# A change to a kernel

A Trainium2 kernel in raw Bass. Each change is traced through the code before it is run; then its result is given, and at the end why.

## The inputs

From the reference program:

~~~python
kernel_name = 'mk_adaln_d1_jaxref_r8_c58ec4'
~~~

The reference program's inputs, by name, type and shape:

~~~text
L0_attn_x: float32 [8, 512, 128]
L0_attn_wq: float32 [1024, 128]
L0_attn_wk: float32 [1024, 128]
L0_attn_wv: float32 [1024, 128]
L0_attn_wo: float32 [128, 1024]
L0_ffn_g_shared: float32 [128]
L0_ffn_W1_s: float32 [2, 128, 512]
L0_ffn_b1_s: float32 [2, 512]
L0_ffn_W2_s: float32 [2, 512, 128]
L0_ffn_b2_s: float32 [2, 128]
L0_ffn_g_routed: float32 [128]
L0_ffn_W1_r: float32 [8, 128, 512]
L0_ffn_b1_r: float32 [8, 512]
L0_ffn_W2_r: float32 [8, 512, 128]
L0_ffn_b2_r: float32 [8, 128]
L0_ffn_centroids: float32 [128, 8]
L0_c: float32 [8, 128]
L0_wmod: float32 [128, 768]
~~~

## The kernel

This version passes the check below. Parts that the changes do not touch are left out, as marked.

~~~python
from contextlib import ExitStack
import concourse.bass as bass
from concourse import mybir
F32 = mybir.dt.float32
F32R = mybir.dt.float32r
ACT = mybir.ActivationFunctionType
ALU = mybir.AluOpType
AX = mybir.AxisListType
ds = bass.ds
P = 128
BATCH, SEQ, C = 8, 512, 128
HEADS, DH = 16, 64
CHUNKS = HEADS
GT = SEQ // HEADS
NPOS = GT * CHUNKS
QUADS = BATCH * SEQ // P
GQ = P // GT
QB = SEQ // P
IT = NPOS // P
KQ = GQ * IT
PAIR = 2
KN = PAIR * KQ
GN = PAIR * GQ
E_S, E_R, HID = 2, 8, 512
E = E_S + E_R
HT = HID // P
EPS_LN = 1e-5
EPS_RMS = float(2.0 ** -23)
NEG = -1.0
TOPK = 2
RING_S, RING_T, RING_P = 2, 2, 4
STEPS = QUADS // PAIR
T_LAG = 3
Q_AT, K_AT, V_AT = (4, 11), (0, 8), 0
Y_AT = 10
RING_G, RING_O = 4, 3
class Count:
    def __init__(self, eng, n):
        self.eng, self.n = eng, n
    def __call__(self, sem, per, count):
        if isinstance(self.n, int):
            if self.n * per + count > 0:
                self.eng.wait_ge(sem, self.n * per + count)
        else:
            self.eng.wait_ge(sem, self.n * per + count)
def chain(eng, sem):
    seen = [0]
    def link(ins):
        seen[0] += 1
        ins.then_inc(sem, 1)
        eng.wait_ge(sem, seen[0])
    return link
def prepare(nc, t, dram):
    with ExitStack() as ctx:
        sem = lambda name: ctx.enter_context(nc.semaphore(name))
        sb = lambda name, shape, dt=F32: ctx.enter_context(nc.sbuf_tensor(name, shape, dt))
# ... lines 57 to 67 left out
        pmod = ctx.enter_context(nc.psum_tensor("pmod", [P, 2, 512], F32))
        pT = ctx.enter_context(nc.psum_tensor("pT", [P, 2, 512], F32))
        pm = ctx.enter_context(nc.psum_tensor("pm", [P, 2, BATCH], F32))
        block = ctx.enter_context(nc.Block())
        @block.sync
        def _(sp):
            sp.dma_start(cT[:], dram["cT"]).then_inc(loaded_c, 16)
            sp.dma_start(wmod[:], dram["wmod"]).then_inc(loaded_c, 16)
            sp.dma_start(t["x"][:], dram["x"].rearrange("(q p) c -> p q c", p=P)).then_inc(loaded_x, 16)
            for name in ("wq", "wk", "wv", "wo"):
                sp.dma_start(t[name][:], dram[name + "T"]).then_inc(loaded_w, 16)
            sp.wait_ge(loaded_w, 4 * 16)
            sp.wait_ge(loaded_x, 16)
        @block.gpsimd
        def _(pool):
            link = chain(pool, pchain)
            link(pool.memset(t["ident"][:], 0.0))
            pool.affine_select(out=t["ident"][:], in_=t["ident"][:], compare_op=ALU.not_equal, fill=1.0,
                               base=0, pattern=[[-1, P]], channel_multiplier=1).then_inc(ident_ready, 1)
            link(pool.memset(t["hT"][:, QUADS:QUADS + 2, :], 0.0))
        @block.scalar
        def _(act):
            act.wait_ge(loaded_c, 32)
            act.activation(ec[:], cT[:], ACT.Exp, scale=NEG).then_inc(exp_c, 1)
            for b in range(BATCH):
                act.wait_ge(modB_done, b + 1)
                act.activation(t["modB"][:, :, b, :], pmod[:, b % 2, :].rearrange("p (k c) -> p k c", c=C),
                               ACT.Copy).then_inc(modB_copied, 1)
            act.wait_ge(var_ready, 1)
            act.activation(t["rstd"][:], t["var"][:], ACT.Sqrt).then_inc(std_ready, 1)
        @block.tensor
        def _(pe):
            pe.wait_ge(silu_ready, 1)
            for k in range(2):
                mm = pe.matmul(pm[:, k, :], wmod[:, k * C:(k + 1) * C], sc[:], start=True, stop=True)
            mm.then_inc(modT_done, 1)
            pe.wait_ge(silu_ready, 2)
            for b in range(BATCH):
                if b >= 2:
                    pe.wait_ge(modB_copied, b - 1)
                pe.matmul(pmod[:, b % 2, :], scB[:, b, :], wmod[:, 2 * C:6 * C], start=True,
                          stop=True).then_inc(modB_done, 1)
            pe.wait_ge(ident_ready, 1)
            for b in range(BATCH):
                pe.wait_ge(z_ready, b + 1)
                if b >= 2:
                    pe.wait_ge(hT_ready, b - 1)
                for q in range(QB):
                    mm = pe.transpose(pT[:, b % 2, q * P:(q + 1) * P], z[:, b % 2, q, :], t["ident"][:])
                mm.then_inc(zT_done, 1)
        @block.vector
        def _(dve):
# ... lines 120 to 127 left out
            layernorm_stats(dve, link, t)
            dve.tensor_scalar(t["var"][:], t["var"][:], EPS_LN, None, ALU.add).then_inc(var_ready, 1)
            dve.wait_ge(modT_done, 1)
            link(dve.tensor_copy(t["saT"][:], pm[:, 0, :]))
# ... lines 132 to 134 left out
            for b in range(BATCH + 1):
                if b < BATCH:
                    if b >= 2:
                        dve.wait_ge(zT_done, b - 1)
                    for q in range(QB):
                        k = b * QB + q
                        ins = dve.tensor_scalar(z[:, b % 2, q, :], t["x"][:, k, :], t["mean"][:, k:k + 1],
                                                t["rstd"][:, k:k + 1], ALU.subtract, ALU.mult)
                    ins.then_inc(z_ready, 1)
                if b >= 1:
                    dve.wait_ge(zT_done, b)
                    dve.tensor_scalar(t["hT"][:, (b - 1) * QB:b * QB, :].rearrange("p q c -> p (q c)"),
                                      pT[:, (b - 1) % 2, :], t["caT"][:, b - 1:b], t["saT"][:, b - 1:b],
                                      ALU.mult, ALU.add).then_inc(hT_ready, 1)
            dve.wait_ge(loaded_w, 4 * 16)
            link(dve.tensor_scalar(t["wq"][:], t["wq"][:], float(DH) ** -0.5, None, ALU.mult))
# ... lines 151 to 162 left out
        ins = dve.bn_stats(st[:, q, :], t["x"][:, q, :])
# ... lines 164 to 173 left out
def attend(nc, t):
    with ExitStack() as ctx:
        sem = lambda name: ctx.enter_context(nc.semaphore(name))
        sb = lambda name, shape, dt=F32: ctx.enter_context(nc.sbuf_tensor(name, shape, dt))
        psum = lambda name, n: ctx.enter_context(nc.psum_tensor(name, [P, n, 512], F32))
        hq_ready, y_done, y_out = sem("hq_ready"), sem("y_done"), sem("y_out")
        q_done, k_done, v_done = sem("q_done"), sem("k_done"), sem("v_done")
        q_hi, k_hi, v_hi, ol_out = sem("q_hi"), sem("k_hi"), sem("v_hi"), sem("ol_out")
        q_lo, k_lo, v_lo = sem("q_lo"), sem("k_lo"), sem("v_lo")
        pv_done, o_out = sem("pv_done"), sem("o_out")
        s_done, max_done, exp_done, rden_done, p_scaled, t_done, t_hi, t_lo = map(
            sem, ("s_done", "max_done", "exp_done", "rden_done", "p_scaled", "t_done", "t_hi", "t_lo"))
        pool_turn, k_copied = sem("pool_turn"), sem("k_copied")
        hq = sb("hq", [P, 2, P])
        Q = sb("Q", [P, 2, GQ, NPOS], F32R)
        KH = sb("KH", [P, 2, GQ, NPOS], F32R)
        KL = sb("KL", [P, 2, GQ, NPOS], F32R)
        V = sb("V", [P, 2, GQ, IT, 2, DH], F32R)
        prob = sb("prob", [P, RING_P, NPOS])
        PH = sb("PH", [P, 2, IT, NPOS], F32R)
        PL = sb("PL", [P, 2, IT, NPOS], F32R)
        OL = sb("OL", [DH, NPOS])
        O = sb("O", [P, CHUNKS // 2, P])
        nmax, den, rden = (sb(name, [P, RING_P]) for name in ("nmax", "den", "rden"))
        ps_s, ps_t, ps_o, ps_q, ps_k, ps_vy = (
            psum("ps_s", RING_S), psum("ps_t", RING_T), psum("ps_o", 1), psum("ps_q", 1), psum("ps_k", 1),
            psum("ps_vy", 1))
        ps_v, ps_y = ps_vy[:, 0, 0:IT * DH], ps_vy[:, 0, IT * DH:IT * DH + C]
        hT, ident = t["hT"], t["ident"]
        def within(n, per, index):
            return not isinstance(n, int) or 0 <= n * per + index < STEPS * per
        def project(pe, n, k):
            cnt, g, kq = Count(pe, n), k // IT, k % KQ
            nxt, slot = 1 - (g // GQ) % 2, g % GQ
            for at, w, bank, low, parts, done in ((Q_AT, t["wq"], ps_q, q_lo, 2, q_done),
                                                  (K_AT, t["wk"], ps_k, k_lo, 2, k_done)):
                if kq not in at:
                    continue
                half = at.index(kq)
                f = 2 * (k // KQ) + half
                cnt(low, parts * 2 * PAIR, parts * (f + 2))
                if half == 0:
                    cnt(hq_ready, PAIR, k // KQ + 2)
                for c in range(4):
                    pair = 4 * half + c
                    mm = pe.matmul(bank[:, 0, c * P:(c + 1) * P], w[:, pair * P:(pair + 1) * P], hq[:, nxt, :],
                                   start=True, stop=True)
                mm.then_inc(done, 1)
            if k % IT == V_AT:
                cnt(v_lo, GN, g + GQ)
                if kq > Y_AT:
                    cnt(y_out, PAIR, k // KQ)
                cnt(hq_ready, PAIR, k // KQ + 2)
                wv = t["wv"][:].rearrange("p (a c d) -> p c a d", c=4, d=DH)
                for c in range(4):
                    mm = pe.matmul(ps_v[c * GT:(c + 1) * GT, :],
                                   hq[:, nxt, slot * GT:(slot + 1) * GT], wv[:, c], start=True, stop=True,
                                   tile_position=(0, c * GT))
                mm.then_inc(v_done, 1)
        def pe_tile(pe, n, k):
            cnt, g, i = Count(pe, n), k // IT, k % IT
            if within(n, KN, k):
                par, slot = (g // GQ) % 2, g % GQ
                if k % KQ == 0:
                    cnt(q_lo, 4 * PAIR, 4 * (k // KQ) + 4)
                    cnt(k_copied, 64 * PAIR, 64 * (k // KQ) + 64)
                cnt(exp_done, KN, k - RING_S + 1)
                for part in (KH, KL):
                    mm = pe.matmul(ps_s[:, k % RING_S, :], Q[:, par, slot, i * P:(i + 1) * P],
                                   part[:, par, slot, :], start=(part is KH), stop=(part is KL))
                mm.then_inc(s_done, 1)
                project(pe, n, k)
            kt = k - T_LAG
            if within(n, KN, kt):
                cnt(p_scaled, KN, kt + 1)
                cnt(t_lo, KN, kt - RING_T + 1)
                for a in range(IT):
                    mm = pe.transpose(ps_t[:, kt % RING_T, a * P:(a + 1) * P],
                                      prob[:, kt % RING_P, a * P:(a + 1) * P], ident[:])
                mm.then_inc(t_done, 1)
            if i in (0, 1):
                gt, a0 = g - 2, 2 * i
                if within(n, GN, gt):
                    if a0 == 0:
                        cnt(t_lo, KN, IT * (gt + 1))
                        cnt(v_lo, GN, gt + 1)
                        cnt(o_out, GN, gt)
                    par, slot = (gt // GQ) % 2, gt % GQ
                    for a in (a0, a0 + 1):
                        for part in (PH, PL):
                            mm = pe.matmul(ps_o[:, 0, :], V[:, par, slot, a].rearrange("p h d -> p (h d)"),
                                           part[:, gt % 2, a, :], start=(a == 0 and part is PH),
                                           stop=(a == IT - 1 and part is PL))
                    if a0:
                        mm.then_inc(pv_done, 1)
            qt = k // KQ - 1
            if k % KQ == Y_AT and within(n, PAIR, qt):
                cnt(o_out, GN, GQ * (qt + 1))
                live = within(n, KN, k)
                cnt(v_lo, GN, g + GQ + 1 if live else GQ)
                for c in range(CHUNKS // 2):
                    mm = pe.matmul(ps_y, O[:, c, :], t["wo"][:, c * C:(c + 1) * C], start=(c == 0),
                                   stop=(c == CHUNKS // 2 - 1))
                mm.then_inc(y_done, 1)
        def by_group(bank, rows):
            return bank[rows, 0, :].rearrange("p (c g t) -> p c g t", c=4, g=GQ)
        def into_groups(buf, rows, par, half, odd):
            v = buf[rows, par, :, :].rearrange("p g (c o t) -> p o c g t", o=2, t=GT)
            return v[:, odd, 4 * half:4 * half + 4]
        HALF = (slice(0, DH), slice(DH, P))
        def act_project(act, n, k):
            cnt, g, kq = Count(act, n), k // IT, k % KQ
            nxt, slot = 1 - (g // GQ) % 2, g % GQ
            if kq in Q_AT:
                half = Q_AT.index(kq)
                cnt(q_done, 2 * PAIR, 2 * (k // KQ) + half + 3)
                for odd in range(2):
                    act.activation(into_groups(Q, HALF[0], nxt, half, odd), by_group(ps_q, HALF[odd]),
                                   ACT.Copy).then_inc(q_hi, 1)
            for odd in range(2):
                if kq - odd in K_AT:
                    half = K_AT.index(kq - odd)
                    cnt(k_done, 2 * PAIR, 2 * (k // KQ) + half + 3)
                    act.activation(into_groups(KH, HALF[0], nxt, half, odd), by_group(ps_k, HALF[odd]),
                                   ACT.Copy).then_inc(k_hi, 1)
            if k % IT == V_AT:
                cnt(v_done, GN, g + GQ + 1)
                cnt(pv_done, GN, g - GQ + 1)
                act.activation(V[:, nxt, slot, :, 0, :], ps_v.rearrange("p (a d) -> p a d", d=DH),
                               ACT.Copy).then_inc(v_hi, 1)
        def act_tile(act, n, k):
            cnt, g, i = Count(act, n), k // IT, k % IT
            if within(n, KN, k):
                cnt(max_done, KN, k + 1)
                cnt(t_done, KN, k - RING_P + 1)
                r = k % RING_P
                act.activation(prob[:, r, :], ps_s[:, k % RING_S, :], ACT.Exp, bias=nmax[:, r:r + 1],
                               accum_out=den[:, r:r + 1]).then_inc(exp_done, 1)
                act_project(act, n, k)
            kt = k - T_LAG
            if within(n, KN, kt):
                gt, it = kt // IT, kt % IT
                cnt(t_done, KN, kt + 1)
                if it == 0:
                    cnt(pv_done, GN, gt - 1)
                act.activation(PH[:, gt % 2, :, it * P:(it + 1) * P],
                               ps_t[:, kt % RING_T, :].rearrange("p (a q) -> p a q", a=IT),
                               ACT.Copy).then_inc(t_hi, 1)
            gt = g - 2
            if i == 2 and within(n, GN, gt):
                cnt(pv_done, GN, gt + 1)
                act.activation(OL[:], ps_o[HALF[1], 0, :], ACT.Copy).then_inc(ol_out, 1)
            qt = k // KQ - 1
            if k % KQ == Y_AT + 1 and within(n, PAIR, qt):
                cnt(y_done, PAIR, qt + 1)
                act.activation(hT[:, ds(n * PAIR + qt, 1), :].rearrange("p q c -> p (q c)"), ps_y,
                               ACT.Copy).then_inc(y_out, 1)
        def dve_project(dve, n, k):
            cnt, g, kq = Count(dve, n), k // IT, k % KQ
            nxt, slot = 1 - (g // GQ) % 2, g % GQ
            for part in (1, 2):
                f = 2 * (k // KQ)
                if kq - part in Q_AT:
                    half, odd = Q_AT.index(kq - part), part - 1
                    cnt(q_hi, 4 * PAIR, 2 * (f + half + 2) + odd + 1)
                    dve.tensor_tensor(into_groups(Q, HALF[1], nxt, half, odd), by_group(ps_q, HALF[odd]),
                                      into_groups(Q, HALF[0], nxt, half, odd), ALU.subtract).then_inc(q_lo, 1)
                if kq - part in K_AT:
                    half, odd, rows = K_AT.index(kq - part), part - 1, HALF[0]
                    cnt(k_hi, 4 * PAIR, 2 * (f + half + 2) + odd + 1)
                    dve.tensor_tensor(into_groups(KL, rows, nxt, half, odd), by_group(ps_k, HALF[odd]),
                                      into_groups(KH, rows, nxt, half, odd), ALU.subtract).then_inc(k_lo, 1)
            if k % IT == V_AT + 1:
                cnt(v_hi, GN, g + GQ + 1)
                dve.tensor_tensor(V[:, nxt, slot, :, 1, :], ps_v.rearrange("p (a d) -> p a d", d=DH),
                                  V[:, nxt, slot, :, 0, :], ALU.subtract).then_inc(v_lo, 1)
        def dve_tile(dve, n, k):
            cnt, g, i = Count(dve, n), k // IT, k % IT
            if within(n, KN, k):
                cnt(s_done, KN, k + 1)
                dve.tensor_reduce(nmax[:, k % RING_P:k % RING_P + 1], ps_s[:, k % RING_S, :], AX.X, ALU.max,
                                  negate=True).then_inc(max_done, 1)
            gt = g - 2
            if i == 3 and within(n, GN, gt):
                slot = gt % GQ
                cnt(ol_out, GN, gt + 1)
                if slot == 0:
                    cnt(y_done, PAIR, gt // GQ)
                for odd in range(2):
                    v = "p (c o t) -> p o c t"
                    ins = dve.tensor_tensor(O[HALF[odd], :, slot * GT:(slot + 1) * GT],
                                            ps_o[HALF[0], 0, :].rearrange(v, o=2, t=GT)[:, odd],
                                            OL[:].rearrange(v, o=2, t=GT)[:, odd], ALU.add)
                ins.then_inc(o_out, 1)
            kt = k - T_LAG - 1
            if within(n, KN, kt):
                gt, it = kt // IT, kt % IT
                cnt(t_hi, KN, kt + 1)
                dve.tensor_tensor(PL[:, gt % 2, :, it * P:(it + 1) * P],
                                  ps_t[:, kt % RING_T, :].rearrange("p (a q) -> p a q", a=IT),
                                  PH[:, gt % 2, :, it * P:(it + 1) * P], ALU.subtract).then_inc(t_lo, 1)
            if within(n, KN, k):
                r = k % RING_P
                cnt(exp_done, KN, k + 1)
                dve.reciprocal(rden[:, r:r + 1], den[:, r:r + 1]).then_inc(rden_done, 1)
                dve_project(dve, n, k)
        def pool_tile(pool, n, k):
            cnt, r = Count(pool, n), k % RING_P
            cnt(rden_done, KN, k + 1)
            pool.sem_inc(pool_turn, 1)
            pool.tensor_scalar(prob[:, r, :], prob[:, r, :], rden[:, r:r + 1], 1.0, ALU.mult,
                               ALU.mult).then_inc(p_scaled, 1)
            if k % KQ == 1:
                quad = k // KQ
                cnt(v_done, GN, GQ * (quad + 1))
                pool.tensor_copy(hq[:, quad, :], hT[:, ds(n * PAIR + quad + 2, 1), :].rearrange("p q c -> p (q c)")
                                 ).then_inc(hq_ready, 1)
        def copy_keys(sp, n, quad):
            cnt, nxt = Count(sp, n), 1 - quad
            for half in range(2):
                for buf, ready in ((KH, k_hi), (KL, k_lo)):
                    cnt(ready, 4 * PAIR, 2 * (2 * quad + half + 3))
                    cols = slice(8 * half * GT, 8 * (half + 1) * GT)
                    sp.dma_start(buf[HALF[1], nxt, :, cols].bitcast(F32), buf[HALF[0], nxt, :, cols].bitcast(F32)).then_inc(k_copied, 16)
        def steps(eng, tile):
            for k in range(KN):
                tile(eng, 0, k)
            with eng.Fori(1, STEPS) as n:
                for k in range(KN):
                    tile(eng, n, k)
        block = ctx.enter_context(nc.Block())
        @block.sync
        def _(sp):
            copy_keys(sp, -1, 1)
            with sp.Fori(0, STEPS) as n:
                for quad in range(PAIR):
                    copy_keys(sp, n, quad)
            sp.wait_ge(k_copied, 64 * (QUADS + 1))
        @block.tensor
        def _(pe):
            for k in range(KQ, KN):
                project(pe, -1, k)
            steps(pe, pe_tile)
            for k in range(Y_AT + 3):
                pe_tile(pe, STEPS, k)
        @block.scalar
        def _(act):
            for k in range(KQ, KN):
                act_project(act, -1, k)
            steps(act, act_tile)
            for k in range(Y_AT + 3):
                act_tile(act, STEPS, k)
        @block.vector
        def _(dve):
            for k in range(KQ, KN):
                dve_project(dve, -1, k)
            steps(dve, dve_tile)
            for k in range(Y_AT + 3):
                dve_tile(dve, STEPS, k)
        @block.gpsimd
        def _(pool):
            for quad in range(2):
                pool.tensor_copy(hq[:, quad, :], hT[:, quad, :]).then_inc(hq_ready, 1)
            steps(pool, pool_tile)
def route(nc, t, dram):
    with ExitStack() as ctx:
        sem = lambda name: ctx.enter_context(nc.semaphore(name))
        sb = lambda name, shape, dt=F32: ctx.enter_context(nc.sbuf_tensor(name, shape, dt))
# ... lines 442 to 455 left out
        p_u = ctx.enter_context(nc.psum_tensor("p_u", [P, 2, 512], F32))
        p_n = ctx.enter_context(nc.psum_tensor("p_n", [P, 2, 512], F32))
        p_l = ctx.enter_context(nc.psum_tensor("p_l", [P, 2, 512], F32))
# ... lines 459 to 461 left out
        def _(sp):
            for name in ("cent", "g2"):
                sp.dma_start(t[name][:], dram[name]).then_inc(w_loaded, 16)
            for e in range(E_S):
                sp.dma_start(t["w1"][:, e, :], dram["w1s"][e]).then_inc(w1_loaded, 16)
                sp.dma_start(t["w2"][:, e, :, :], dram["w2s"][e].rearrange("(h p) c -> p h c", p=P)).then_inc(w_loaded, 16)
            for e in range(E_R):
                sp.dma_start(t["w1"][:, E_S + e, :], dram["w1r"][e]).then_inc(w1_loaded, 16)
                sp.dma_start(t["w2"][:, E_S + e, :, :], dram["w2r"][e].rearrange("(h p) c -> p h c", p=P)).then_inc(w_loaded, 16)
            sp.dma_start(t["b1"][:, 0:E_S * HT], dram["b1s"]).then_inc(w_loaded, 16)
            sp.dma_start(t["b1"][:, E_S * HT:], dram["b1r"]).then_inc(w_loaded, 16)
            sp.dma_start(t["b2"][0:E_S, :], dram["b2s"]).then_inc(w_loaded, 16)
            sp.dma_start(t["b2"][E_S:E, :], dram["b2r"]).then_inc(w_loaded, 16)
            sp.wait_ge(w_loaded, 16 * (6 + E))
        @block.gpsimd
        def _(pool):
            link = chain(pool, pchain)
            link(pool.memset(lower[:], 1.0))
            pool.affine_select(out=lower[:], in_=lower[:], compare_op=ALU.is_gt, fill=0.0, base=0,
                               pattern=[[1, E_R], [-1, E_R]], channel_multiplier=0).then_inc(lower_ready, 1)
        @block.scalar
        def _(act):
            act.wait_ge(var_ready, 1)
            act.activation(t["rstd"][:], t["var"][:], ACT.Sqrt).then_inc(std_ready, 1)
            for k in range(QUADS):
                if k % QB == 0:
                    act.wait_ge(u_ready, k // QB + 1)
                if k >= 2:
                    act.wait_ge(ms_ready, k - 1)
                act.activation(sq[:, k % 2, :], t["u"][:, k, :], ACT.Square, accum_out=ms[:, k:k + 1]).then_inc(ms_ready, 1)
            act.wait_ge(mse_ready, 1)
            act.activation(rr[:], rr[:], ACT.Sqrt).then_inc(rms_ready, 1)
            for b in range(BATCH + 1):
                if b < BATCH:
                    act.wait_ge(tr_done, b + 1)
                    if b >= 2:
                        act.wait_ge(logit_done, b - 1)
                    act.activation(uT[:, b % 2, :], p_u[:, b % 2, :], ACT.Copy).then_inc(uT_ready, 1)
                if b >= 1:
                    act.wait_ge(logit_done, b)
                    act.activation(logit[:, (b - 1) * QB:b * QB, :],
                                   p_l[:, (b - 1) % 2, 0:QB * E_R].rearrange("p (q e) -> p q e", e=E_R),
                                   ACT.Copy).then_inc(logit_ready, 1)
            act.wait_ge(logit_ready, BATCH)
            act.activation(logit[:], logit[:], ACT.Exp, scale=NEG).then_inc(expl, 1)
        @block.tensor
        def _(pe):
            pe.wait_ge(w_loaded, 16 * (6 + E))
            for b in range(BATCH + 1):
                if b < BATCH:
                    pe.wait_ge(un_ready, b + 1)
                    if b >= 2:
                        pe.wait_ge(uT_ready, b - 1)
                        pe.wait_ge(unT_ready, b - 1)
                    for q in range(QB):
                        pe.transpose(p_u[:, b % 2, q * P:(q + 1) * P], t["u"][:, b * QB + q, :], t["ident"][:])
                        mm = pe.transpose(p_n[:, b % 2, q * P:(q + 1) * P], un[:, b % 2, q, :], t["ident"][:])
                    mm.then_inc(tr_done, 1)
                if b >= 1:
                    pe.wait_ge(uT_ready, b)
                    if b >= 3:
                        pe.wait_ge(logit_ready, b - 2)
                    for q in range(QB):
                        mm = pe.matmul(p_l[:, (b - 1) % 2, q * E_R:(q + 1) * E_R], uT[:, (b - 1) % 2, q * P:(q + 1) * P],
                                       t["cent"][:], start=True, stop=True)
                    mm.then_inc(logit_done, 1)
        @block.vector
        def _(dve):
            link = chain(dve, dchain)
            def spread(k, b):
                return t["modB"][:, k, b, :].unsqueeze(1).to_broadcast([P, QB, C])
# ... lines 533 to 540 left out
            layernorm_stats(dve, link, t)
            dve.tensor_scalar(t["var"][:], t["var"][:], EPS_LN, None, ALU.add).then_inc(var_ready, 1)
            dve.wait_ge(std_ready, 1)
            link(dve.reciprocal(t["rstd"][:], t["rstd"][:]))
            for b in range(BATCH):
# ... lines 546 to 550 left out
                link(dve.tensor_tensor(t["u"][:, sl, :], z[:, b % 2, :, :], spread(2, b), ALU.mult))
                dve.tensor_tensor(t["u"][:, sl, :], t["u"][:, sl, :], spread(1, b), ALU.add).then_inc(u_ready, 1)
            dve.wait_ge(ms_ready, QUADS)
            dve.tensor_scalar(rr[:], ms[:], 1.0 / C, EPS_RMS, ALU.mult, ALU.add).then_inc(mse_ready, 1)
            dve.wait_ge(rms_ready, 1)
            link(dve.reciprocal(rr[:], rr[:]))
            for b in range(BATCH + 1):
                if b < BATCH:
                    if b >= 2:
                        dve.wait_ge(tr_done, b - 1)
                    for k in range(b * QB, (b + 1) * QB):
                        ins = dve.tensor_scalar(un[:, b % 2, k % QB, :], t["u"][:, k, :], rr[:, k:k + 1], None, ALU.mult)
                    ins.then_inc(un_ready, 1)
                if b >= 1:
                    dve.wait_ge(tr_done, b)
# ... lines 566 to 591 left out
def mix(nc, t, dram):
    with ExitStack() as ctx:
        sem = lambda name: ctx.enter_context(nc.semaphore(name))
        sb = lambda name, shape, dt=F32: ctx.enter_context(nc.sbuf_tensor(name, shape, dt))
# ... lines 596 to 598 left out
        G = sb("G", [P, RING_G, 512])
# ... lines 600 to 603 left out
        p_h = ctx.enter_context(nc.psum_tensor("p_h", [P, RING_G, 512], F32))
        p_o = ctx.enter_context(nc.psum_tensor("p_o", [P, RING_O, 512], F32))
        p_g = ctx.enter_context(nc.psum_tensor("p_g", [P, 512], F32))
        block = ctx.enter_context(nc.Block())
        units = [(e, h) for e in range(E) for h in range(HT)]
        U = len(units)
        SUMS = 1 + E_R
# ... lines 611 to 613 left out
        def _(pool):
            with pool.Fori(0, BATCH) as b:
                pool.wait_ge(gT_done, b + 1)
                pool.tensor_copy(gq[:], t["gate"][:, ds(b * QB, QB), :]).then_inc(gq_ready, 1)
        @block.tensor
        def _(pe):
            pe.sem_inc(w2_done, RING_G)
            pe.sem_inc(gT_done, 1)
            with pe.Fori(0, BATCH) as b:
                pe.wait_ge(gq_ready, b + 1)
                for q in range(QB):
                    mm = pe.transpose(p_g[0:E, q * P:(q + 1) * P], gq[:, q, :], t["ident"][:])
                mm.then_inc(gT_done, 1)
                def second(u):
                    e, h = units[u]
                    s = sum_of(e)
                    first = h == 0 and e in (0, *range(E_S, E))
                    if first:
                        pe.wait_ge(out_taken, b * SUMS + s + 1)
                    if u == 0:
                        pe.wait_ge(gT_ready, b + 1)
                        for q in range(QB):
                            pe.matmul(p_o[:, s % RING_O, q * P:(q + 1) * P], gT[:, q, :], t["b2"][:], start=(q == 0),
                                      stop=False, skip_group_check=True)
                    pe.wait_ge(g_ready, b * U + u + 1)
                    for q in range(QB):
                        mm = pe.matmul(p_o[:, s % RING_O, q * P:(q + 1) * P], G[:, u % RING_G, q * P:(q + 1) * P],
                                       t["w2"][:, e, h, :], start=(first and q == 0 and u > 0), stop=closes(u),
                                       skip_group_check=True)
                    mm.then_inc(w2_done, 1)
                for u in range(U + 1):
                    if u < U:
                        e, h = units[u]
                        pe.matmul(p_h[:, u % RING_G, :], t["w1"][:, e, h * P:(h + 1) * P],
                                  t["unT"][:, ds(b * 512, 512)], start=True, stop=True).then_inc(h_done, 1)
                    if u >= 1:
                        second(u - 1)
        @block.scalar
        def _(act):
            with act.Fori(0, BATCH) as b:
                for u in range(U):
                    act.wait_ge(w2_done, b * U + u + 1)
                    act.wait_ge(h_done, b * U + u + 1)
                    act.activation(G[:, u % RING_G, :], p_h[:, u % RING_G, :], ACT.Gelu,
                                   bias=t["b1"][:, u:u + 1]).then_inc(g_ready, 1)
        @block.vector
        def _(dve):
            dve.sem_inc(out_taken, RING_O)
            with dve.Fori(0, BATCH) as b:
                dve.wait_ge(gT_done, b + 2)
                dve.tensor_copy(gT[:].rearrange("e q p -> e (q p)"), p_g[0:E, :]).then_inc(gT_ready, 1)
                for s in range(SUMS):
                    last = (E_S + s) * HT
                    if s:
                        dve.wait_ge(acc_ready, b * SUMS + s)
                    dve.wait_ge(w2_done, b * U + last + RING_G)
                    bank = p_o[:, s % RING_O, :].rearrange("p (q c) -> p q c", c=C)
                    if s == 0:
                        ins = dve.tensor_tensor(acc[:], bank, t["u"][:, ds(b * QB, QB), :], ALU.add)
                    else:
                        for q in range(QB):
                            gate = t["gate"][:].rearrange("p q e -> p (q e)")[:, ds(b * (QB * E) + q * E + E_S + s - 1, 1)]
                            ins = dve.scalar_tensor_tensor(out=acc[:, q, :], in0=bank[:, q, :], scalar=gate,
                                                           in1=acc[:, q, :], op0=ALU.mult, op1=ALU.add)
                    ins.then_inc(acc_ready, 1)
                    dve.wait_ge(acc_ready, b * SUMS + s + 1)
                    dve.sem_inc(out_taken, 1)
                dve.wait_ge(stored, b * 16 + 16)
                dve.tensor_tensor(res[:], acc[:], t["modB"][:, 3, ds(b, 1), :].to_broadcast([P, QB, C]),
                                  ALU.mult).then_inc(res_ready, 1)
                dve.wait_ge(res_ready, b * 2 + 1)
                dve.tensor_tensor(res[:], res[:], t["x"][:, ds(b * QB, QB), :], ALU.add).then_inc(res_ready, 1)
        @block.sync
        def _(sp):
            sp.sem_inc(stored, 16)
            out = dram["out"].rearrange("(b q p) c -> b p q c", q=QB, p=P)
            with sp.Fori(0, BATCH) as b:
                sp.wait_ge(res_ready, b * 2 + 2)
                sp.dma_start(out[ds(b, 1)].rearrange("b p q c -> (b p) q c"), res[:]).then_inc(stored, 16)
            sp.wait_ge(stored, 16 * (BATCH + 1))
def program(nc, dram):
    with ExitStack() as ctx:
        t = {}
        def keep(name, shape, dt=F32):
            t[name] = ctx.enter_context(nc.sbuf_tensor("t_" + name, shape, dt))
# ... lines 699 to 707 left out
        with ExitStack() as first:
            for name in ("wq", "wk", "wv", "wo"):
                t[name] = first.enter_context(nc.sbuf_tensor("t_" + name, [P, CHUNKS * DH], F32))
# ... lines 711 to 723 left out
def kernel(L0_attn_x, L0_attn_wq, L0_attn_wk, L0_attn_wv, L0_attn_wo, L0_ffn_g_shared, L0_ffn_W1_s, L0_ffn_b1_s,
# ... lines 725 to 742 left out
    dram = {k[:-5]: nc.dram_tensor(k, v.shape, F32, kind="ExternalInput").ap() for k, v in arrays.items()}
    dram["out"] = nc.dram_tensor("out_dram", (BATCH * SEQ, C), F32, kind="ExternalOutput").ap()
# ... lines 745 to 748 left out
~~~

## The check

Each version is built for the chip and then run in the instruction-level simulator with its race detector on. The run must end, and the outputs must be finite and agree with the reference within bounds. A version can fail by a data race, a semaphore race, a deadlock, NaN or inf, wrong values, a read of memory that it has not written, or a refusal by the build. The simulator fills memory that was never written with NaN and refuses most reads of bytes that still belong to an earlier tile.

## Change 1, to the kernel above

~~~diff
--- before.py
+++ after.py
@@ -31,8 +31,10 @@
 RING_S, RING_T, RING_P = 2, 2, 4
 STEPS = QUADS // PAIR
 T_LAG = 3
-Q_AT, K_AT, V_AT = (4, 11), (0, 8), 0
-Y_AT = 10
+QK_AT, V_AT = (0, 4, 8, 12), (2, 5, 9, 11)
+Y_AT = (13, 15)
+PV_LAG = 10
+FN, PN = 4 * PAIR, GN // 2
 RING_G, RING_O = 4, 3
 class Count:
     def __init__(self, eng, n):
@@ -177,53 +179,48 @@
         sb = lambda name, shape, dt=F32: ctx.enter_context(nc.sbuf_tensor(name, shape, dt))
         psum = lambda name, n: ctx.enter_context(nc.psum_tensor(name, [P, n, 512], F32))
         hq_ready, y_done, y_out = sem("hq_ready"), sem("y_done"), sem("y_out")
-        q_done, k_done, v_done = sem("q_done"), sem("k_done"), sem("v_done")
-        q_hi, k_hi, v_hi, ol_out = sem("q_hi"), sem("k_hi"), sem("v_hi"), sem("ol_out")
-        q_lo, k_lo, v_lo = sem("q_lo"), sem("k_lo"), sem("v_lo")
-        pv_done, o_out = sem("pv_done"), sem("o_out")
-        s_done, max_done, exp_done, rden_done, p_scaled, t_done, t_hi, t_lo = map(
-            sem, ("s_done", "max_done", "exp_done", "rden_done", "p_scaled", "t_done", "t_hi", "t_lo"))
-        pool_turn, k_copied = sem("pool_turn"), sem("k_copied")
+        qk_done, part_hi, part_lo, k_copied = sem("qk_done"), sem("part_hi"), sem("part_lo"), sem("k_copied")
+        v_done, v_ready = sem("v_done"), sem("v_ready")
+        pv_done, o_dve, o_act = sem("pv_done"), sem("o_dve"), sem("o_act")
+        s_done, max_done, exp_done, rden_done, p_scaled, t_done, t_out = map(
+            sem, ("s_done", "max_done", "exp_done", "rden_done", "p_scaled", "t_done", "t_out"))
+        pool_turn = sem("pool_turn")
         hq = sb("hq", [P, 2, P])
         Q = sb("Q", [P, 2, GQ, NPOS], F32R)
         KH = sb("KH", [P, 2, GQ, NPOS], F32R)
         KL = sb("KL", [P, 2, GQ, NPOS], F32R)
-        V = sb("V", [P, 2, GQ, IT, 2, DH], F32R)
+        V = sb("V", [P, 2, GQ, IT, DH])
         prob = sb("prob", [P, RING_P, NPOS])
-        PH = sb("PH", [P, 2, IT, NPOS], F32R)
-        PL = sb("PL", [P, 2, IT, NPOS], F32R)
-        OL = sb("OL", [DH, NPOS])
+        PT = sb("PT", [P, GQ, IT, NPOS])
         O = sb("O", [P, CHUNKS // 2, P])
         nmax, den, rden = (sb(name, [P, RING_P]) for name in ("nmax", "den", "rden"))
-        ps_s, ps_t, ps_o, ps_q, ps_k, ps_vy = (
-            psum("ps_s", RING_S), psum("ps_t", RING_T), psum("ps_o", 1), psum("ps_q", 1), psum("ps_k", 1),
-            psum("ps_vy", 1))
+        ps_s, ps_t, ps_o, ps_qk, ps_vy = (
+            psum("ps_s", RING_S), psum("ps_t", RING_T), psum("ps_o", 2), psum("ps_qk", 1), psum("ps_vy", 1))
         ps_v, ps_y = ps_vy[:, 0, 0:IT * DH], ps_vy[:, 0, IT * DH:IT * DH + C]
         hT, ident = t["hT"], t["ident"]
+        HALF = (slice(0, DH), slice(DH, P))
         def within(n, per, index):
             return not isinstance(n, int) or 0 <= n * per + index < STEPS * per
+        def fill_of(k):
+            return 4 * (k // KQ + 1) + QK_AT.index(k % KQ)
         def project(pe, n, k):
-            cnt, g, kq = Count(pe, n), k // IT, k % KQ
-            nxt, slot = 1 - (g // GQ) % 2, g % GQ
-            for at, w, bank, low, parts, done in ((Q_AT, t["wq"], ps_q, q_lo, 2, q_done),
-                                                  (K_AT, t["wk"], ps_k, k_lo, 2, k_done)):
-                if kq not in at:
-                    continue
-                half = at.index(kq)
-                f = 2 * (k // KQ) + half
-                cnt(low, parts * 2 * PAIR, parts * (f + 2))
-                if half == 0:
-                    cnt(hq_ready, PAIR, k // KQ + 2)
+            cnt, quad, kq = Count(pe, n), k // KQ, k % KQ
+            nxt = 1 - quad
+            if kq in QK_AT:
+                f = QK_AT.index(kq)
+                w, half = (t["wk"], t["wq"])[f % 2], f // 2
+                cnt(part_lo, FN * 2, 2 * fill_of(k))
+                if f == 0:
+                    cnt(hq_ready, PAIR, quad + 2)
                 for c in range(4):
                     pair = 4 * half + c
-                    mm = pe.matmul(bank[:, 0, c * P:(c + 1) * P], w[:, pair * P:(pair + 1) * P], hq[:, nxt, :],
+                    mm = pe.matmul(ps_qk[:, 0, c * P:(c + 1) * P], w[:, pair * P:(pair + 1) * P], hq[:, nxt, :],
                                    start=True, stop=True)
-                mm.then_inc(done, 1)
-            if k % IT == V_AT:
-                cnt(v_lo, GN, g + GQ)
-                if kq > Y_AT:
-                    cnt(y_out, PAIR, k // KQ)
-                cnt(hq_ready, PAIR, k // KQ + 2)
+                mm.then_inc(qk_done, 1)
+            if kq in V_AT:
+                slot = V_AT.index(kq)
+                cnt(v_ready, GN, GQ * (quad + 1) + slot)
+                cnt(y_out, PAIR, quad - 1)
                 wv = t["wv"][:].rearrange("p (a c d) -> p c a d", c=4, d=DH)
                 for c in range(4):
                     mm = pe.matmul(ps_v[c * GT:(c + 1) * GT, :],
@@ -231,12 +228,12 @@
                                    tile_position=(0, c * GT))
                 mm.then_inc(v_done, 1)
         def pe_tile(pe, n, k):
-            cnt, g, i = Count(pe, n), k // IT, k % IT
+            cnt, kq = Count(pe, n), k % KQ
             if within(n, KN, k):
-                par, slot = (g // GQ) % 2, g % GQ
-                if k % KQ == 0:
-                    cnt(q_lo, 4 * PAIR, 4 * (k // KQ) + 4)
-                    cnt(k_copied, 64 * PAIR, 64 * (k // KQ) + 64)
+                par, slot, i = (k // KQ) % 2, kq // IT, k % IT
+                if kq == 0:
+                    cnt(part_lo, FN * 2, 8 * (k // KQ + 1))
+                    cnt(k_copied, 64 * PAIR, 64 * (k // KQ + 1))
                 cnt(exp_done, KN, k - RING_S + 1)
                 for part in (KH, KL):
                     mm = pe.matmul(ps_s[:, k % RING_S, :], Q[:, par, slot, i * P:(i + 1) * P],
@@ -246,63 +243,65 @@
             kt = k - T_LAG
             if within(n, KN, kt):
                 cnt(p_scaled, KN, kt + 1)
-                cnt(t_lo, KN, kt - RING_T + 1)
+                cnt(t_out, KN, kt - RING_T + 1)
                 for a in range(IT):
                     mm = pe.transpose(ps_t[:, kt % RING_T, a * P:(a + 1) * P],
                                       prob[:, kt % RING_P, a * P:(a + 1) * P], ident[:])
                 mm.then_inc(t_done, 1)
-            if i in (0, 1):
-                gt, a0 = g - 2, 2 * i
-                if within(n, GN, gt):
-                    if a0 == 0:
-                        cnt(t_lo, KN, IT * (gt + 1))
-                        cnt(v_lo, GN, gt + 1)
-                        cnt(o_out, GN, gt)
-                    par, slot = (gt // GQ) % 2, gt % GQ
-                    for a in (a0, a0 + 1):
-                        for part in (PH, PL):
-                            mm = pe.matmul(ps_o[:, 0, :], V[:, par, slot, a].rearrange("p h d -> p (h d)"),
-                                           part[:, gt % 2, a, :], start=(a == 0 and part is PH),
-                                           stop=(a == IT - 1 and part is PL))
-                    if a0:
-                        mm.then_inc(pv_done, 1)
+            p, j = (k - PV_LAG) // 8, (k - PV_LAG) % 8
+            if within(n, PN, p):
+                half, a = j // IT, j % IT
+                cols = slice(half * 256, half * 256 + 256)
+                if a == 0:
+                    cnt(t_out, KN, 8 * p + IT + 2 * (half + 1))
+                if j == 0:
+                    cnt(v_ready, GN, 2 * (p + 1))
+                    cnt(o_dve, 2 * PN, 2 * (p - 1))
+                    cnt(o_act, 2 * PN, 2 * (p - 1))
+                for m in range(2):
+                    g = 2 * p + m
+                    mm = pe.matmul(ps_o[HALF[m], p % 2, cols], V[:, (g // GQ) % 2, g % GQ, a, :],
+                                   PT[:, g % GQ, a, cols], start=(j == 0), stop=(a == IT - 1),
+                                   tile_position=(0, m * DH), skip_group_check=True)
+                if j == 7:
+                    mm.then_inc(pv_done, 1)
             qt = k // KQ - 1
-            if k % KQ == Y_AT and within(n, PAIR, qt):
-                cnt(o_out, GN, GQ * (qt + 1))
-                live = within(n, KN, k)
-                cnt(v_lo, GN, g + GQ + 1 if live else GQ)
-                for c in range(CHUNKS // 2):
+            if kq in Y_AT and within(n, PAIR, qt):
+                if kq == Y_AT[0]:
+                    cnt(o_dve, 2 * PN, 4 * (qt + 1))
+                    cnt(o_act, 2 * PN, 4 * (qt + 1))
+                    cnt(v_ready, GN, GQ * (qt + (3 if within(n, KN, k) else 2)))
+                y_part = Y_AT.index(kq)
+                for c in range(4 * y_part, 4 * y_part + 4):
                     mm = pe.matmul(ps_y, O[:, c, :], t["wo"][:, c * C:(c + 1) * C], start=(c == 0),
-                                   stop=(c == CHUNKS // 2 - 1))
-                mm.then_inc(y_done, 1)
-        def by_group(bank, rows):
-            return bank[rows, 0, :].rearrange("p (c g t) -> p c g t", c=4, g=GQ)
+                                   stop=(c == CHUNKS // 2 - 1), skip_group_check=True)
+                if y_part:
+                    mm.then_inc(y_done, 1)
+        def by_group(rows):
+            return ps_qk[rows, 0, :].rearrange("p (c g t) -> p c g t", c=4, g=GQ)
         def into_groups(buf, rows, par, half, odd):
             v = buf[rows, par, :, :].rearrange("p g (c o t) -> p o c g t", o=2, t=GT)
             return v[:, odd, 4 * half:4 * half + 4]
-        HALF = (slice(0, DH), slice(DH, P))
+        def o_half(m, p, odd):
+            slot = (2 * p + m) % GQ
+            return (O[HALF[odd], :, slot * GT:(slot + 1) * GT],
+                    ps_o[HALF[m], p % 2, :].rearrange("p (c o t) -> p o c t", o=2, t=GT)[:, odd])
+        def before_o(cnt, p, odd):
+            if odd == 0:
+                cnt(pv_done, PN, p + 1)
+                if p % 2 == 0:
+                    cnt(y_done, PAIR, p // 2)
         def act_project(act, n, k):
-            cnt, g, kq = Count(act, n), k // IT, k % KQ
-            nxt, slot = 1 - (g // GQ) % 2, g % GQ
-            if kq in Q_AT:
-                half = Q_AT.index(kq)
-                cnt(q_done, 2 * PAIR, 2 * (k // KQ) + half + 3)
-                for odd in range(2):
-                    act.activation(into_groups(Q, HALF[0], nxt, half, odd), by_group(ps_q, HALF[odd]),
-                                   ACT.Copy).then_inc(q_hi, 1)
+            cnt = Count(act, n)
             for odd in range(2):
-                if kq - odd in K_AT:
-                    half = K_AT.index(kq - odd)
-                    cnt(k_done, 2 * PAIR, 2 * (k // KQ) + half + 3)
-                    act.activation(into_groups(KH, HALF[0], nxt, half, odd), by_group(ps_k, HALF[odd]),
-                                   ACT.Copy).then_inc(k_hi, 1)
-            if k % IT == V_AT:
-                cnt(v_done, GN, g + GQ + 1)
-                cnt(pv_done, GN, g - GQ + 1)
-                act.activation(V[:, nxt, slot, :, 0, :], ps_v.rearrange("p (a d) -> p a d", d=DH),
-                               ACT.Copy).then_inc(v_hi, 1)
+                if (k - odd) % KQ in QK_AT:
+                    ks = k - odd
+                    f = QK_AT.index(ks % KQ)
+                    cnt(qk_done, FN, fill_of(ks) + 1)
+                    act.activation(into_groups((KH, Q)[f % 2], HALF[0], 1 - ks // KQ, f // 2, odd),
+                                   by_group(HALF[odd]), ACT.Copy).then_inc(part_hi, 1)
         def act_tile(act, n, k):
-            cnt, g, i = Count(act, n), k // IT, k % IT
+            cnt = Count(act, n)
             if within(n, KN, k):
                 cnt(max_done, KN, k + 1)
                 cnt(t_done, KN, k - RING_P + 1)
@@ -315,65 +314,50 @@
                 gt, it = kt // IT, kt % IT
                 cnt(t_done, KN, kt + 1)
                 if it == 0:
-                    cnt(pv_done, GN, gt - 1)
-                act.activation(PH[:, gt % 2, :, it * P:(it + 1) * P],
+                    cnt(pv_done, PN, gt // 2 - 1)
+                act.activation(PT[:, gt % GQ, :, it * P:(it + 1) * P],
                                ps_t[:, kt % RING_T, :].rearrange("p (a q) -> p a q", a=IT),
-                               ACT.Copy).then_inc(t_hi, 1)
-            gt = g - 2
-            if i == 2 and within(n, GN, gt):
-                cnt(pv_done, GN, gt + 1)
-                act.activation(OL[:], ps_o[HALF[1], 0, :], ACT.Copy).then_inc(ol_out, 1)
-            qt = k // KQ - 1
-            if k % KQ == Y_AT + 1 and within(n, PAIR, qt):
+                               ACT.Copy).then_inc(t_out, 1)
+            p, odd = (k - PV_LAG) // 8 - 1, (k - PV_LAG) % 8
+            if odd < 2 and within(n, PN, p):
+                before_o(cnt, p, odd)
+                o, sums = o_half(1, p, odd)
+                act.activation(o, sums, ACT.Copy).then_inc(o_act, 1)
+            qt = k // KQ - 2
+            if k % KQ == 0 and within(n, PAIR, qt):
                 cnt(y_done, PAIR, qt + 1)
                 act.activation(hT[:, ds(n * PAIR + qt, 1), :].rearrange("p q c -> p (q c)"), ps_y,
                                ACT.Copy).then_inc(y_out, 1)
         def dve_project(dve, n, k):
-            cnt, g, kq = Count(dve, n), k // IT, k % KQ
-            nxt, slot = 1 - (g // GQ) % 2, g % GQ
-            for part in (1, 2):
-                f = 2 * (k // KQ)
-                if kq - part in Q_AT:
-                    half, odd = Q_AT.index(kq - part), part - 1
-                    cnt(q_hi, 4 * PAIR, 2 * (f + half + 2) + odd + 1)
-                    dve.tensor_tensor(into_groups(Q, HALF[1], nxt, half, odd), by_group(ps_q, HALF[odd]),
-                                      into_groups(Q, HALF[0], nxt, half, odd), ALU.subtract).then_inc(q_lo, 1)
-                if kq - part in K_AT:
-                    half, odd, rows = K_AT.index(kq - part), part - 1, HALF[0]
-                    cnt(k_hi, 4 * PAIR, 2 * (f + half + 2) + odd + 1)
-                    dve.tensor_tensor(into_groups(KL, rows, nxt, half, odd), by_group(ps_k, HALF[odd]),
-                                      into_groups(KH, rows, nxt, half, odd), ALU.subtract).then_inc(k_lo, 1)
-            if k % IT == V_AT + 1:
-                cnt(v_hi, GN, g + GQ + 1)
-                dve.tensor_tensor(V[:, nxt, slot, :, 1, :], ps_v.rearrange("p (a d) -> p a d", d=DH),
-                                  V[:, nxt, slot, :, 0, :], ALU.subtract).then_inc(v_lo, 1)
+            cnt, quad, kq = Count(dve, n), k // KQ, k % KQ
+            for late in (1, 2):
+                if (k - late) % KQ in QK_AT:
+                    ks, odd = k - late, late - 1
+                    f = QK_AT.index(ks % KQ)
+                    par, half = 1 - ks // KQ, f // 2
+                    cnt(part_hi, 2 * FN, 2 * fill_of(ks) + odd + 1)
+                    hi, lo = ((KH, KL), (Q, Q))[f % 2]
+                    dve.tensor_tensor(into_groups(lo, HALF[f % 2], par, half, odd), by_group(HALF[odd]),
+                                      into_groups(hi, HALF[0], par, half, odd), ALU.subtract).then_inc(part_lo, 1)
+            if kq in V_AT:
+                slot = V_AT.index(kq)
+                cnt(v_done, GN, GQ * (quad + 1) + slot + 1)
+                cnt(pv_done, PN, 2 * (quad - 1) + slot // 2 + 1)
+                dve.tensor_copy(V[:, 1 - quad, slot, :, :], ps_v.rearrange("p (a d) -> p a d", d=DH)
+                                ).then_inc(v_ready, 1)
         def dve_tile(dve, n, k):
-            cnt, g, i = Count(dve, n), k // IT, k % IT
+            cnt = Count(dve, n)
+            r = k % RING_P
             if within(n, KN, k):
                 cnt(s_done, KN, k + 1)
-                dve.tensor_reduce(nmax[:, k % RING_P:k % RING_P + 1], ps_s[:, k % RING_S, :], AX.X, ALU.max,
+                dve.tensor_reduce(nmax[:, r:r + 1], ps_s[:, k % RING_S, :], AX.X, ALU.max,
                                   negate=True).then_inc(max_done, 1)
-            gt = g - 2
-            if i == 3 and within(n, GN, gt):
-                slot = gt % GQ
-                cnt(ol_out, GN, gt + 1)
-                if slot == 0:
-                    cnt(y_done, PAIR, gt // GQ)
-                for odd in range(2):
-                    v = "p (c o t) -> p o c t"
-                    ins = dve.tensor_tensor(O[HALF[odd], :, slot * GT:(slot + 1) * GT],
-                                            ps_o[HALF[0], 0, :].rearrange(v, o=2, t=GT)[:, odd],
-                                            OL[:].rearrange(v, o=2, t=GT)[:, odd], ALU.add)
-                ins.then_inc(o_out, 1)
-            kt = k - T_LAG - 1
-            if within(n, KN, kt):
-                gt, it = kt // IT, kt % IT
-                cnt(t_hi, KN, kt + 1)
-                dve.tensor_tensor(PL[:, gt % 2, :, it * P:(it + 1) * P],
-                                  ps_t[:, kt % RING_T, :].rearrange("p (a q) -> p a q", a=IT),
-                                  PH[:, gt % 2, :, it * P:(it + 1) * P], ALU.subtract).then_inc(t_lo, 1)
+            p, odd = (k - PV_LAG) // 8 - 1, (k - PV_LAG) % 8
+            if odd < 2 and within(n, PN, p):
+                before_o(cnt, p, odd)
+                o, sums = o_half(0, p, odd)
+                dve.tensor_copy(o, sums).then_inc(o_dve, 1)
             if within(n, KN, k):
-                r = k % RING_P
                 cnt(exp_done, KN, k + 1)
                 dve.reciprocal(rden[:, r:r + 1], den[:, r:r + 1]).then_inc(rden_done, 1)
                 dve_project(dve, n, k)
@@ -385,16 +369,17 @@
                                ALU.mult).then_inc(p_scaled, 1)
             if k % KQ == 1:
                 quad = k // KQ
-                cnt(v_done, GN, GQ * (quad + 1))
+                cnt(qk_done, FN, 4 * (quad + 1))
                 pool.tensor_copy(hq[:, quad, :], hT[:, ds(n * PAIR + quad + 2, 1), :].rearrange("p q c -> p (q c)")
                                  ).then_inc(hq_ready, 1)
         def copy_keys(sp, n, quad):
             cnt, nxt = Count(sp, n), 1 - quad
             for half in range(2):
-                for buf, ready in ((KH, k_hi), (KL, k_lo)):
-                    cnt(ready, 4 * PAIR, 2 * (2 * quad + half + 3))
+                for buf, ready in ((KH, part_hi), (KL, part_lo)):
+                    cnt(ready, 2 * FN, 2 * (4 * (quad + 1) + 2 * half + 1))
                     cols = slice(8 * half * GT, 8 * (half + 1) * GT)
-                    sp.dma_start(buf[HALF[1], nxt, :, cols].bitcast(F32), buf[HALF[0], nxt, :, cols].bitcast(F32)).then_inc(k_copied, 16)
+                    sp.dma_start(buf[HALF[1], nxt, :, cols].bitcast(F32),
+                                 buf[HALF[0], nxt, :, cols].bitcast(F32)).then_inc(k_copied, 16)
         def steps(eng, tile):
             for k in range(KN):
                 tile(eng, 0, k)
@@ -414,21 +399,21 @@
             for k in range(KQ, KN):
                 project(pe, -1, k)
             steps(pe, pe_tile)
-            for k in range(Y_AT + 3):
+            for k in range(KQ + 1):
                 pe_tile(pe, STEPS, k)
         @block.scalar
         def _(act):
             for k in range(KQ, KN):
                 act_project(act, -1, k)
             steps(act, act_tile)
-            for k in range(Y_AT + 3):
+            for k in range(KQ + 1):
                 act_tile(act, STEPS, k)
         @block.vector
         def _(dve):
             for k in range(KQ, KN):
                 dve_project(dve, -1, k)
             steps(dve, dve_tile)
-            for k in range(Y_AT + 3):
+            for k in range(KQ + 1):
                 dve_tile(dve, STEPS, k)
         @block.gpsimd
         def _(pool):
~~~

### Trace

1. The hunks, in order.
- Constants: `QK_AT`, `V_AT`, `Y_AT = (13, 15)`, `PV_LAG = 10`, FN = 8, PN = 4. KQ = 16, KN = 32, GN = 8; N = 2n + quad is the global quad.
- Allocation: Q/K semaphores merged; `v_ready`, `t_out`, `o_dve`, `o_act` new; `V`, `PT` fp32; `ps_o` two banks; `ps_qk` one.
- `project`: four fills of `ps_qk`; V at four tiles; new `y_out` wait.
- `pe_tile`: PV per pair p into `ps_o[HALF[m], p % 2]`; Y in two parts.
- Helpers `o_half`, `before_o`; `act_project` without the V copy.
- `act_tile`: `PT`, `O`, and `ps_y` read at kq 0.
- `dve_project`, `dve_tile`: low parts, `V` copy, `O` copy.
- `pool_tile`, `copy_keys`: new counts. Tails run k = 0..16.
The allocation of `hT` in `program` is left out.

2. Space and operands. Banks: 2+2+2+1+1 = 8. `PT` is 32 KiB, equal to `PH` plus `PL`; `V` drops from 16 to 8 KiB. The PV matmul is fp32 [128,64] by [128,256], and its output starts at partition 64m, matching `tile_position=(0, m * DH)`. Each DVE instruction has one PSUM input at most.

3. `ps_qk`. Can fill F overwrite unread data? `cnt(part_lo, FN * 2, 2 * fill_of(k))` asks 2F. Prologue: −16 + 2(8+f) = 0, 2, 4, 6. Quad 0, kq 0: 8. Each `part_lo` follows its `part_hi`, so both readers have finished. ScalarE reading `HALF[1]` can overlap VectorE reading `HALF[0]`. The Trainium skill, "PSUM — Partial Sum Buffer", states that collisions are per bank and quadrant, and that different quadrants run clean. The last low part comes at kq 14, and the scores wait 8(N+1), which covers it.

4. `copy_keys`. K fills are f = 0 and 2. Prologue waits: −16 + 2(9 + 2·half) = 2 and 6, the counts after fills 0 and 2. Can the next quad's DMAs fill `k_copied` early? They need `part_hi` from a fill that PE issues after its wait for 64(N+1), so only the intended four count. That wait also precedes the fill that leads to `KH` being rewritten.

5. `hq`. The pool waits `qk_done` 4(N+1), the kq 12 fill of quad N−1. The V matmuls read the same slot, last at kq 11. The Trainium skill, "TensorE: Matmul & The Clock Gate", states that matmuls start and end in program order, so kq 12 covers them. The removed `hq_ready` wait in the V branch is already taken at kq 0 under `if f == 0`: prologue 1, quad 0 asks 2.

6. PV flags. Pair 0 runs k = 10..17. At j = 0 both m have `start`, on quadrants 0-1 and 2-3. Does m = 1 clear the bits of m = 0? The PSUM page cited in step 3 limits the cleared region to the bank times the quadrants written, so it does not. At j = 4, columns 256:512 have clear bits and are overwritten; j = 5..7 add. The groups use disjoint columns, the condition that page sets.

7. `PT`. For p = 0, half 0 waits `t_out` 6: tile 5, group 1, columns 128:256. Half 1 waits 8. ScalarE copies those at k = 8 and k = 10, before PE needs them at 10 and 14. Its writes of tiles 6 and 7 touch columns 256:512 only. Reuse: group 4 waits `pv_done` 4//2 − 1 = 1, raised at k = 17, needed at k = 19. In the loop k = 0, 1 give p = −2, g = −4, −3, parity 1, slots 0, 1, bank 0: global pair 4n − 2, consistent.

8. `V`. Slots written in quad N were read by pairs 2(N−1) and 2(N−1)+1; the wait asks that index plus one. Slot 0 at kq 2 needs the pair ending at k = 16N + 1. Slot 2 at kq 9 needs the pair ending in the same tile k = 16N + 9. A cycle? After the V matmuls PE waits only on `p_scaled` for k−3 and `t_out` for k−5, both from earlier tiles, then raises `pv_done`. No cycle forms. Pair p waits `v_ready` 2(p+1), written a quad earlier.

9. `ps_o` and `O`. Pair p is copied at k = 8p + 18, 19 after `pv_done` p+1. PE then writes the other bank. Pair p waits `o_dve`, `o_act` 2(p−1), the copies of p−2 in its bank. VectorE and ScalarE read `HALF[0]` and `HALF[1]`, and write slots 2p and 2p+1: disjoint bytes. Even p waits `y_done` p//2: p = 2 asks 1, raised at k = 31, needed at k = 34. Odd p is issued behind that wait. Y of quad 0 at k = 29 waits 4, reached at k = 27. The `[:, odd]` view sends chunk 2c+odd to `O[HALF[odd], c]`, the layout Y contracts.

10. The shared bank `ps_vy`. In quad N ScalarE reads `ps_y` of N−2 at kq 0, raising `y_out` to N−1; `cnt(y_out, PAIR, quad - 1)` asks N−1 before any V matmul. N = 2 asks 1. Y at kq 13 waits `v_ready` 4(N+2), all V copies so far: N = 1 asks 12. No `start=True` V matmul falls between kq 13 and 15, so c = 4..7 accumulate. The sequence Y read, V writes and reads, Y write is fully ordered.

11. The tail. `project` does not run, so no `y_out` wait guards the Y write at k = 13 against ScalarE's read of quad 30 at k = 0. Is it open? PE waits `o_act` 128, raised by the ScalarE copy at k = 11. The PSUM page states that the ScalarE queue is strict FIFO and that an increment on an engine instruction fires at completion; the k = 0 read sits many instructions earlier, so the chain holds. Totals: `v_ready` 128 + 4 = 132 = 33·4; `pv_done` 64 at k = 9; `y_done` 32 at k = 15; `hT[31]` written at k = 16.

12. `hT` write for quad N−2. The pool read that row for `hq` earlier; PE waited on `hq_ready` before the matmuls leading to `y_done`. Loop waits stay positive for n ≥ 1, the lowest being 2n − 1, 4n − 1 and 8n − 4. Each new semaphore has one incrementing engine.

13. Weighing. No count misses, no cycle forms, and PV in fp32 loses no precision. The riskiest new accesses are the tail write of `ps_y`, closed only by `cnt(o_act, 2 * PN, 4 * (qt + 1))`, and the unstarted half at j = 4, closed by `start=(j == 0)`. The version is expected to pass.

Verdict before the run: it passes the check (chance of passing: 80 in 100).

### Result

The version passed the check.

## Why change 1 passed

A near version failed with a data race:

~~~text
PsumBankConflict: PSUM bank conflict (core 0): Activation READ(ps_o) and the earlier DVE READ(ps_o) both use PSUM bank 4, partitions 0-31, and nothing orders them: the earlier instruction is DVE instruction #162 and engine Activation is only synchronized with DVE instructions through #161.
Prior Instruction I-2198 : DVE TensorCopy wait:S[pv_done]>=1 out=[dt.float32@O_set:[[1024, 64], [128, 8], [1, 32]]] in=[dt.float32@ps_o_set:[[1024, 64], [64, 8], [1, 32]]]  update:S[o_dve]++1
[cut]
~~~

From that version to this one:

~~~diff
--- before.py
+++ after.py
@@ -287,6 +287,6 @@
             return (O[HALF[odd], :, slot * GT:(slot + 1) * GT],
                     ps_o[HALF[m], p % 2, :].rearrange("p (c o t) -> p o c t", o=2, t=GT)[:, odd])
-        def before_o(cnt, p, m):
-            if m == 0:
+        def before_o(cnt, p, odd):
+            if odd == 0:
                 cnt(pv_done, PN, p + 1)
                 if p % 2 == 0:
@@ -319,8 +319,8 @@
                                ps_t[:, kt % RING_T, :].rearrange("p (a q) -> p a q", a=IT),
                                ACT.Copy).then_inc(t_out, 1)
-            p, m = (k - PV_LAG) // 8 - 1, (k - PV_LAG) % 8
-            if m < 2 and within(n, PN, p):
-                before_o(cnt, p, m)
-                o, sums = o_half(m, p, 1)
+            p, odd = (k - PV_LAG) // 8 - 1, (k - PV_LAG) % 8
+            if odd < 2 and within(n, PN, p):
+                before_o(cnt, p, odd)
+                o, sums = o_half(1, p, odd)
                 act.activation(o, sums, ACT.Copy).then_inc(o_act, 1)
             qt = k // KQ - 2
@@ -353,8 +353,8 @@
                 dve.tensor_reduce(nmax[:, r:r + 1], ps_s[:, k % RING_S, :], AX.X, ALU.max,
                                   negate=True).then_inc(max_done, 1)
-            p, m = (k - PV_LAG) // 8 - 1, (k - PV_LAG) % 8
-            if m < 2 and within(n, PN, p):
-                before_o(cnt, p, m)
-                o, sums = o_half(m, p, 0)
+            p, odd = (k - PV_LAG) // 8 - 1, (k - PV_LAG) % 8
+            if odd < 2 and within(n, PN, p):
+                before_o(cnt, p, odd)
+                o, sums = o_half(0, p, odd)
                 dve.tensor_copy(o, sums).then_inc(o_dve, 1)
             if within(n, KN, k):
~~~

The riskiest place is the evacuation of `ps_o`. ScalarE and VectorE both copy pair p out of bank `p % 2` after the same `pv_done` wait, with no semaphore between them. The Trainium skill, "PSUM — Partial Sum Buffer", states that two engines on one bank and 32-partition quadrant collide, reads against reads and disjoint columns included, while different quadrants of one bank run clean.

This version splits by partition. `o_half(0, p, odd)` keeps VectorE on `ps_o[HALF[0], ...]`, partitions 0-63. `o_half(1, p, odd)` keeps ScalarE on partitions 64-127. The column set `odd` changes from tile to tile. Their writes go to slots 2p and 2p+1 of `O` (mod GQ), disjoint bytes.

The near version split by column: `o_half(m, p, 1)` on ScalarE, `o_half(m, p, 0)` on VectorE. At m = 0 both read `HALF[0]` of one bank. The message shows exactly that: an Activation read and a DVE `TensorCopy` read of `ps_o`, bank 4, partitions 0-31, the DVE one waiting only `pv_done>=1`. Its pattern `[[1024, 64], [64, 8], [1, 32]]` is pair 0, 64 partitions, even chunks. The message and the skill page agree. The chip was not run.

The trace in hindsight. Step 9 decided it: VectorE reads `HALF[0]`, ScalarE `HALF[1]` of the bank, under the bank-and-quadrant rule cited in step 3. One claim is false, without effect on the verdict: step 13 says that the tail write of `ps_y` is closed only by the `o_act` wait. At k = 6 of the tail PE also waits for `t_out` 512 (p = -1, half 1), which ScalarE raises at k = 2, after its read of `ps_y` at k = 0, so that wait orders the write too. Step 9 did not repeat that rule and closed on disjoint bytes for the `O` writes; the near run shows the partition split is what carries it. Step 13 ranked the tail `ps_y` write and the j = 4 overwrite as riskiest, not this split. The pass settles both for the simulator only; on the chip, not run. No step leaned on left-out lines.

To carry over. When the evacuation of one PSUM bank is shared between ScalarE and VectorE with no semaphore between them, check that each engine stays on its own 32-partition quadrants. A split by columns of the same partitions collides even though both only read.
